# A change to a kernel

A Trainium2 kernel in raw Bass. Each change is traced through the code before it is run; then its result is given, and at the end why.

## The inputs

From the reference program:

~~~python
kernel_name = 'mk_seq_postln_d2_jaxref_r8_29ec37'
~~~

The reference program's inputs, by name, type and shape:

~~~text
L0_attn_resid_pre: float32 [8, 256, 128]
L0_attn_W_Q: float32 [16, 128, 64]
L0_attn_b_Q: float32 [16, 64]
L0_attn_W_K: float32 [16, 128, 64]
L0_attn_b_K: float32 [16, 64]
L0_attn_W_V: float32 [16, 128, 64]
L0_attn_b_V: float32 [16, 64]
L0_attn_W_O: float32 [16, 64, 128]
L0_attn_b_O: float32 [128]
L0_attn_ln1_w: float32 [128]
L0_attn_ln1_b: float32 [128]
L0_attn_ln2_w: float32 [128]
L0_attn_ln2_b: float32 [128]
L0_ffn_Wr: float32 [128, 16]
L0_ffn_br: float32 [16]
L0_ffn_W1: float32 [16, 128, 256]
L0_ffn_b1: float32 [16, 256]
L0_ffn_W2: float32 [16, 256, 128]
L0_ffn_b2: float32 [16, 128]
L1_attn_W1: float32 [1, 128]
L1_attn_b1: float32 [128]
L1_attn_W2: float32 [256, 128]
L1_ffn_wqkv: float32 [2, 128, 1536]
L1_ffn_q_scale: float32 [2, 64]
L1_ffn_k_scale: float32 [2, 64]
L1_ffn_wo: float32 [2, 512, 128]
L1_ffn_ln_g: float32 [2, 128]
L1_ffn_ln_b: float32 [2, 128]
L1_ffn_w1: float32 [2, 128, 682]
L1_ffn_b1: float32 [2, 682]
L1_ffn_w2: float32 [2, 341, 128]
L1_ffn_b2: float32 [2, 128]
~~~

## The kernel

This version passes the check below. Parts that the changes do not touch are left out, as marked.

~~~python
import concourse.bass as bass
from concourse import mybir
from contextlib import ExitStack
F32 = mybir.dt.float32
BF16 = mybir.dt.bfloat16
I32 = mybir.dt.int32
ALU = mybir.AluOpType
ACT = mybir.ActivationFunctionType
AX = mybir.AxisListType
P = 128
D = 128
B, S = 8, 256
TB = S // P
NT = B * TB
CH = 4
NC = NT // CH
EPS = 1e-5
H0, DH = 16, 64
PAIRS0 = H0 // 2
SLOTS = B * PAIRS0
WCOLS = 3 * P + 2
NE, HE = 16, 256
KE = HE // P
EROWS = NT * P
TILES = 2 * NT + NE - 1
XB = 6
UP_BANKS, DOWN_BANKS = (2, 3, 6), (4, 5, 7)
WROW = HE + KE
# ... lines 29 to 39 left out
def build_program(nc, A, out):
    with ExitStack() as ctx:
# ... lines 42 to 53 left out
        batch_rows = sb("batch_rows", [P, B])
# ... lines 55 to 62 left out
        steps = sb("steps", [P, TILES])
# ... lines 64 to 67 left out
        w_qkv0 = sb("w_qkv0", [P, PAIRS0, WCOLS])
        w_o0 = sb("w_o0", [P, PAIRS0, D])
# ... lines 70 to 111 left out
        xT = sb("xT", [P, NT * P])
# ... lines 113 to 121 left out
        qkv_in, wo_in, bias_in = sem("qkv_in"), sem("wo_in"), sem("bias_in")
        const_ready = sem("const_ready")
# ... lines 124 to 126 left out
        phase_done = sem("phase_done")
        def apart(eng):
            eng.wait_ge(const_ready, 1)
        def c_count(c, which):
            return min(2 * c + 3, 2 * NC) if which else max(2 * c, 1)
        def end_phase(eng, n):
            eng.drain().then_inc(phase_done, 1)
            eng.wait_ge(phase_done, 4 * n)
        rows_var, rows_rstd, a_xn, a_tr = (sem(n) for n in ("rows_var", "rows_rstd", "a_xn", "a_tr"))
        xn = x3
        bv_wide = acc[:, 0:PAIRS0, :]
        bv_ready = sem("bv_ready")
        bo_ready = sem("bo_ready")
        wst = [from_scratch(WCOLS) for i in range(4)]
        xst = [from_scratch(S) for i in range(4)]
# ... lines 142 to 146 left out
        xsum = from_scratch(B)
        vtot = from_scratch(PAIRS0 * (P + 2))
        outside = sb("outside", [P, SLOTS * 2])
        outsideT = sb("outsideT", [P, P])
        vout = sb("vout", [P, B, D])
# ... lines 152 to 157 left out
        zfill = sb("zfill", [P, NE * EROWS * D // (SLOTS * P)])
        d_fill = sem("d_fill")
        xd = nc.dram_tensor("routed_in", (NE * EROWS, D), F32, kind="Internal").ap()
        xd_fill = xd.rearrange("(g p r) d -> p g (r d)", g=SLOTS, p=P)
        staged = [sem(f"b_staged{i}") for i in range(4)]
        (b_zero, b_qk, b_qksb, b_v, b_vsb, b_s, b_nb, b_e, b_r, b_p, b_t0, b_t1, b_pt0, b_pt1, b_z, b_zsb) = (
# ... lines 164 to 169 left out
        def later(count):
            return not isinstance(count, int) or count > 0
        def run_slots(eng, slot):
# ... lines 173 to 175 left out
            with eng.Fori(0, (full[1] - full[0]) // 4) as i:
# ... lines 177 to 195 left out
        (c_x0, c_top, c_o, c_mid, c_u, c_var, c_rstd, c_x1, c_xtps, c_xt, c_lg, c_sub, c_exp, c_comb,
# ... lines 197 to 200 left out
        w1all = from_big(NE, WROW)
        w2all = from_big(NE, KE, D)
# ... lines 203 to 213 left out
        past = from_scratch(TILES, NE)
        tile_e = from_scratch(TILES)
        tile_c = from_scratch(TILES)
        tile_j = from_scratch(TILES)
# ... lines 218 to 222 left out
        tile_ei = sb("tile_ei", [1, TILES], I32)
        tile_row = sb("tile_row", [1, TILES], I32)
        xtile = [from_scratch(D) for i in range(XB)]
        xtT = [from_scratch(P) for i in range(3)]
        w1s = [from_scratch(WROW) for i in range(3)]
        gE = [from_scratch(KE, P) for i in range(3)]
        otile = [from_scratch(D) for i in range(4)]
        base = x0
        od = nc.dram_tensor("routed_out", (TILES * P, D), F32, kind="Internal").ap()
        x_tile = [sem(f"x_tile{i}") for i in range(XB)]
        o_tile = [sem(f"o_tile{i}") for i in range(4)]
        SELECTED, PLACED, MAPPED, RETURNS = 1, 2, 3, 4
        (d_w, d_b1, d_route, d_rank, d_sent, d_tr, d_xT, d_up, d_g, d_down, d_out) = (
            sem(f"d_{n}") for n in ("w", "b1", "route", "rank", "sent", "tr", "xT", "up", "g", "down", "out"))
# ... lines 237 to 255 left out
        def batch_live(b):
            return 0 <= b < B
        def run_batches(eng, batch):
            for b in range(-3, B):
# ... lines 260 to 270 left out
        hT = two(from_scratch, S)
# ... lines 272 to 286 left out
        hg = from_scratch(3, S)
        UNITS = LAYERS * B
        (f_xc, f_xT, f_hT, f_qk, f_sq, f_rot, f_add, f_ss, f_rk, f_kn, f_rq, f_rq8, f_vps, f_v, f_tr, f_trs,
         f_s, f_nb, f_e, f_p, f_r, f_pp, f_vm, f_t, f_pt0, f_pt1, f_z, f_zsb, f_wo, f_xm, f_sh, f_var, f_rstd, f_hn,
         f_h2ps, f_h2, f_g, f_a, f_gl, f_hg, f_w2, f_x, f_wqk, f_wv, f_wwo, f_wf1, f_wf2) = (
             sem(f"f_{n}") for n in (
                 "xc", "xT", "hT", "qk", "sq", "rot", "add", "ss", "rk", "kn", "rq", "rq8", "vps", "v", "tr",
                 "trs", "s", "nb", "e", "p", "r", "pp", "vm", "t", "pt0", "pt1", "z", "zsb", "wo", "xm", "sh", "var", "rstd",
                 "hn", "h2ps", "h2", "g", "a", "gl", "hg", "w2", "x", "wqk", "wv", "wwo", "wf1", "wf2"))
        layer_in = sem("layer_in")
        h_out = sem("h_out")
        def live(m):
            return not isinstance(m, int) or 0 <= m < UNITS
        def hidden_bank(half_, c):
            return bank(7)[0:FCH[c][1], c * S:(c + 1) * S] if c < 2 else bank(6)[0:FCH[c][1], half_ * S:(half_ + 1) * S]
        def layer1_load(load, la, parts):
            if "qk" in parts:
                load(wqkv1[:, 0:2 * INNER], A["L1_ffn_wqkv"][la, :, 0:2 * INNER])
            if "v" in parts:
                load(wqkv1[:, 2 * INNER:], A["L1_ffn_wqkv"][la, :, 2 * INNER:])
            if "o" in parts:
                load(wo1[:], A["L1_ffn_wo"][la].rearrange("(a p) d -> p a d", p=P))
            if "f1" in parts:
                load(wf1[:], A["L1_ffn_w1"][la])
            if "f2" in parts:
                load(wf2[:, 0:2, :], A["L1_ffn_w2"][la, 0:256, :].rearrange("(c p) d -> p c d", p=P))
                load(wf2[0:HID - 256, 2, :], A["L1_ffn_w2"][la, 256:HID, :])
                load(wf2[HID - 256:HID - 255, 2, :], A["L1_ffn_b2"][la:la + 1, :])
        def one(name):
            return A[name].rearrange("(a d) -> a d", a=1)
        def run_steps(eng, step, after=None):
            full = (2, UNITS - 4)
            for n in range(-3, full[0]):
                step(n, n % 2)
            with eng.Fori(0, (full[1] - full[0]) // 2) as i:
                for s in range(2):
                    step(i * 2 + (full[0] + s), s)
            for n in range(full[1], UNITS + 2):
                step(n, n % 2)
                if after:
                    after(n - full[1])
            if after:
                after(2 * NC - 2)
                after(2 * NC - 1)
        out_sem = sem("out_sem")
        N_ROWS = (6, 17)
        block = ctx.enter_context(nc.Block())
        @block.sync
        def _(sp_):
            sp_.dma_start(x0[:], A["L0_attn_resid_pre"].rearrange("b (t p) d -> p (b t) d", p=P)).then_inc(x_in, 16)
            sp_.wait_ge(rows_zero, 1)
            for r, src_ in ((R_LN1W, one("L0_attn_ln1_w")), (R_LN1B, one("L0_attn_ln1_b")), (R_CB1, one("L1_attn_b1"))):
                sp_.dma_start(vrows[0][r:r + 1, :], src_).then_inc(rows_in[0], 16)
            for r, name in ((R_BQ, "Q"), (R_BK, "K"), (R_BV, "V")):
                sp_.dma_start(vrows[0][r:r + PAIRS0, :], A[f"L0_attn_b_{name}"].rearrange("(a two) k -> a (two k)", two=2)
                              ).then_inc(rows_in[0], 16)
            for j, name in enumerate("QKV"):
                for h in range(2):
                    o = j * P + h * DH
                    sp_.dma_start(w_qkv0[:, :, o:o + DH],
                                  A[f"L0_attn_W_{name}"].rearrange("(a two) d k -> two d a k", two=2)[h]).then_inc(qkv_in, 16)
            sp_.dma_start(w_o0[:], A["L0_attn_W_O"].rearrange("h k d -> (h k) d").rearrange("(a p) d -> p a d", p=P)
                          ).then_inc(wo_in, 16)
            sp_.dma_start(bo_all[:], A["L0_attn_b_O"].partition_broadcast(P)).then_inc(bias_in, 16)
            sp_.dma_start(ln2b[:], A["L0_attn_ln2_b"].partition_broadcast(P)).then_inc(bias_in, 16)
            sp_.wait_ge(rows_zero, 2)
            def rows(r, n, src, w=P):
                sp_.dma_start(vrows[1][r:r + n, 0:w], src).then_inc(rows_in[1], 16)
            rows(R_B1, NE * KE, A["L0_ffn_b1"].rearrange("e (k p) -> (e k) p", p=P))
            for la in range(LAYERS):
                rows(R_LV + LV * la, 1, A["L1_ffn_ln_g"][la:la + 1, :])
                rows(R_LV + LV * la + 1, 1, A["L1_ffn_ln_b"][la:la + 1, :])
                for half in range(2):
                    for c, (o, w) in enumerate(FCH):
                        rows(R_LV + LV * la + 2 + 3 * half + c, 1,
                             A["L1_ffn_b1"][la:la + 1, half * HID + o:half * HID + o + w], w)
            def load(dst, src):
                sp_.dma_start(dst, src).then_inc(w_in, 16)
            load(ln2w[:], A["L0_attn_ln2_w"].partition_broadcast(P))
            load(w_r[:], A["L0_ffn_Wr"])
            load(br[:], A["L0_ffn_br"].partition_broadcast(P))
            load(b2e[:], A["L0_ffn_b2"])
            load(w1c[:], A["L1_attn_W1"].rearrange("a d -> (a d)").partition_broadcast(P))
            load(w2c[:], A["L1_attn_W2"].rearrange("(a p) d -> p a d", p=P))
            load(tab[:], A["tables"].rearrange("j (t p) k -> p j t k", p=P))
            for j, name in enumerate(("q", "k")):
                load(qks[:, j], A[f"L1_ffn_{name}_scale"].rearrange("a b -> (a b)").partition_broadcast(P)
                     .rearrange("p (a b) -> p a b", a=LAYERS))
            layer1_load(load, 0, ("qk", "v", "o", "f1", "f2"))
            sp_.wait_ge(phase_done, 4)
            sp_.wait_ge(qkv_in, 6 * 16)
            sp_.wait_ge(b_zero, 1)
            def stage(b, a, g, s):
                if later(g - 3):
                    sp_.wait_ge(b_v, g - 3)
                    sp_.wait_ge(b_qksb, g - 3)
                sp_.dma_start(wst[s][:], w_qkv0[:, a, :]).then_inc(staged[s], 16)
                sp_.dma_start(xst[s][:], xT[:, bass.ds(b * S, S)]).then_inc(staged[s], 16)
                sp_.dma_start(xd_fill[:, bass.ds(g, 1), :].rearrange("p a n -> p (a n)"), zfill[:]).then_inc(d_fill, 16)
            for a in range(PAIRS0):
                stage(0, a, a, a % 4)
            with sp_.Fori(1, B) as b:
                with sp_.Fori(0, PAIRS0 // 4) as pp:
                    for r in range(4):
                        stage(b, pp * 4 + r, b * PAIRS0 + pp * 4 + r, r)
            sp_.wait_ge(c_o, NC)
            sp_.dma_start(w1all[:, :, 0:HE], A["L0_ffn_W1"].rearrange("e d h -> d e h")).then_inc(d_w, 16)
            for k in range(KE):
                sp_.dma_start(w2all[:, :, k, :], A["L0_ffn_W2"].rearrange("e (k p) d -> k p e d", p=P)[k]
                              ).then_inc(d_w, 16)
            sp_.wait_ge(d_route, MAPPED)
            rows_of = [sp_.value_load(tile_row[0:1, j:j + 1]) for j in range(TILES)]
            sp_.wait_ge(d_sent, 2 * NT * 16)
            def fetch(j):
                if j >= XB:
                    sp_.wait_ge(d_tr, j - XB + 1)
                sp_.dma_start(xtile[j % XB], xd[bass.ds(rows_of[j], P), :]).then_inc(x_tile[j % XB], 16)
            def put(j):
                sp_.wait_ge(d_out, j + 1)
                sp_.dma_start(od[j * P:(j + 1) * P, :], otile[j % 4]).then_inc(o_tile[j % 4], 16)
            for j in range(TILES + XB):
                if j < TILES:
# ... lines 409 to 415 stand in the diff
            n_in = [32]
            def second(dst, src_):
                sp_.dma_start(dst, src_).then_inc(layer_in, 16)
                n_in[0] += 16
            for ready in (f_wqk, f_wv, f_wwo, f_wf1, f_wf2):
                sp_.sem_inc(ready, B)
            sp_.wait_ge(f_rot, 4 * B)
            second(rotc[:], rot[:, 1])
            layer1_load(second, 1, ("qk",))
            sp_.wait_ge(layer_in, n_in[0])
            sp_.sem_inc(f_wqk, B)
            sp_.wait_ge(f_vps, 2 * B)
            layer1_load(second, 1, ("v",))
            sp_.wait_ge(layer_in, n_in[0])
            sp_.sem_inc(f_wv, B)
            sp_.wait_ge(f_wo, B)
            layer1_load(second, 1, ("o",))
            sp_.wait_ge(layer_in, n_in[0])
            sp_.sem_inc(f_wwo, B)
            sp_.wait_ge(f_hg, B)
            second(lv[:], vec[:, R_LV + LV:R_LV + 2 * LV])
            layer1_load(second, 1, ("f1",))
            sp_.wait_ge(layer_in, n_in[0])
            sp_.sem_inc(f_wf1, B)
            sp_.wait_ge(f_w2, B)
            layer1_load(second, 1, ("f2",))
            sp_.wait_ge(layer_in, n_in[0])
            sp_.sem_inc(f_wf2, B)
            outc = out.rearrange("b (t p) d -> p (b t) d", p=P)
            for c in range(NC):
                sp_.wait_ge(h_out, c + 1)
                sp_.dma_start(outc[:, c * CH:(c + 1) * CH, :], x5[:, c * CH:(c + 1) * CH, :]).then_inc(out_sem, 16)
            sp_.wait_ge(out_sem, 16 * NC)
        @block.gpsimd
        def _(pool):
            pool.memset(mhalf[:], -0.5)
            pool.memset(least[:], 1e-24)
            pool.memset(onecol[:], 1.0)
            pool.memset(ident[:], 0.0)
            pool.memset(causal[:], 1.0)
            pool.memset(band[:], 0.0)
            pool.memset(shift[:], 0.0)
            pool.memset(carry[:], 0.0)
            pool.memset(batch_rows[:], 1.0)
            pool.drain()
            pool.affine_select(out=ident[:], in_=ident[:], compare_op=ALU.not_equal, fill=1.0, base=0,
                               pattern=[[-1, P]], channel_multiplier=1)
            pool.affine_select(out=causal[:], in_=causal[:], compare_op=ALU.is_ge, fill=0.0, base=0,
                               pattern=[[-1, P]], channel_multiplier=1)
            pool.affine_select(out=band[:], in_=band[:], compare_op=ALU.is_ge, fill=NEG, base=0,
                               pattern=[[0, TB], [-1, P]], channel_multiplier=1)
            pool.affine_select(out=shift[:], in_=shift[:], compare_op=ALU.not_equal, fill=1.0, base=1,
                               pattern=[[-1, P]], channel_multiplier=1)
            pool.affine_select(out=carry[:], in_=carry[:], compare_op=ALU.not_equal, fill=1.0,
                               base=-(P - 1), pattern=[[-1, P]], channel_multiplier=1)
            pool.drain()
            pool.affine_select(out=band[:], in_=band[:], compare_op=ALU.is_ge, fill=NEG, base=WIN,
                               pattern=[[0, TB], [1, P]], channel_multiplier=-1)
            pool.drain()
            pool.memset(band[0:WIN, 1, WIN:P], 0.0)
            pool.drain()
            pool.affine_select(out=band[0:WIN, 1, WIN:P], in_=band[0:WIN, 1, WIN:P], compare_op=ALU.is_ge, fill=NEG,
                               base=0, pattern=[[1, WIN]], channel_multiplier=-1)
            pool.tensor_copy(identb[:], ident[:])
            pool.affine_select(out=batch_rows[:], in_=batch_rows[:], compare_op=ALU.is_ge, fill=0.0, base=0,
                               pattern=[[-H0, B]], channel_multiplier=1)
            pool.drain()
            pool.affine_select(out=batch_rows[:], in_=batch_rows[:], compare_op=ALU.is_ge, fill=0.0, base=H0 - 1,
                               pattern=[[H0, B]], channel_multiplier=-1)
            pool.memset(lower[:], 1.0)
            pool.memset(ones[:], 1.0)
            pool.memset(within[:], 1.0)
            pool.iota(ebase[:], [[EROWS, NE]], base=0, channel_multiplier=0, allow_small_or_imprecise_dtypes=True)
            pool.iota(steps[:], [[1, TILES]], base=0, channel_multiplier=0, allow_small_or_imprecise_dtypes=True)
            pool.drain()
            pool.memset(within[:, :, 0], 0.0)
            pool.affine_select(out=lower[:], in_=lower[:], compare_op=ALU.is_ge, fill=0.0, base=-1,
                               pattern=[[1, P]], channel_multiplier=-1)
            pool.drain().then_inc(const_ready, 1)
            for c in range(NC):
                pool.wait_ge(rows_var, c + 1)
                pool.tensor_tensor(rstd[:, c, :], ve[:, c, :], mhalf[:, 0:CH], ALU.pow).then_inc(rows_rstd, 1)
            end_phase(pool, 1)
            pool.wait_ge(bo_ready, 1)
            pool.wait_ge(bias_in, 32)
            def bias_add(c):
                y = x0[:, c * CH:(c + 1) * CH, :]
                pool.tensor_tensor(x3[:, c * CH:(c + 1) * CH, :], y, bo_all[:].unsqueeze(1).to_broadcast([P, CH, D]),
                                   ALU.add)
            def ln2_add(c):
                y = x0[:, c * CH:(c + 1) * CH, :]
                return pool.tensor_tensor(y, y, ln2b[:].unsqueeze(1).to_broadcast([P, CH, D]), ALU.add)
            def normalise(g, s, t):
                pool.wait_ge(b_r, g * 2 + t + 1)
                n = P if t == 0 else S
                y = pr[s][:, t, :, 0:n]
                pool.tensor_tensor(y, y, rs[s][:, t, :].unsqueeze(2).to_broadcast([P, 2, n]), ALU.mult).then_inc(b_p, 1)
            def outside_probs(g, s):
                pool.tensor_tensor(outside[:, bass.ds(g * 2, 2)], pr[s][:, 0, :, P], rs[s][:, 0, :], ALU.mult)
            def slot(g, r, q):
                s = r % 2
                if isinstance(g, int) and g in (-4, -3):
                    bias_add(2 * g + 8)
                    bias_add(2 * g + 9)
                    pool.drain()
                if slot_live(g + 2): normalise(g + 2, s, 0)
                if slot_live(g + 2): outside_probs(g + 2, s)
                if slot_live(g + 2): normalise(g + 2, s, 1)
                if isinstance(g, int) and g in (-1, 0, 1):
                    ln2_add(g + 1)
                if isinstance(g, int) and g == SLOTS - 1:
                    ln2_add(NC - 1)
                    pool.drain().then_inc(c_x0, 1)
            run_slots(pool, slot)
            end_phase(pool, 2)
            pool.memset(top2[:], -1.0)
            pool.drain().then_inc(c_top, 1)
            def ln_rstd(c, which):
                k = 2 * (c % 2) + which
                pool.tensor_tensor(rstd[:, k, :], ve[:, k, :], mhalf[:, 0:CH], ALU.pow).then_inc(c_rstd, 1)
            for q in range(NC + 1):
                if q < NC:
                    pool.wait_ge(c_mid, q + 1)
                    pool.tensor_tensor(uC[q % 2], mid[q % 2], x0[:, q * CH:(q + 1) * CH, :], ALU.add).then_inc(c_u, 1)
                    pool.wait_ge(c_var, c_count(q, 0))
                    ln_rstd(q, 0)
                if q >= 1:
                    pool.wait_ge(c_var, c_count(q - 1, 1))
                    ln_rstd(q - 1, 1)
            pool.wait_ge(d_route, PLACED)
            pool.wait_ge(d_fill, SLOTS * 16)
            for t in range(NT):
                for k in range(2):
                    pool.indirect_dma_start(out=xd, out_offset=bass.IndirectOffsetOnAxis(ap=sloti[:, k, t:t + 1], axis=0),
                                            in_=acc[:, t, :], in_offset=None).then_inc(d_sent, 16)
            pool.wait_ge(d_route, RETURNS)
            for i in range(4):
                pool.wait_ge(o_tile[i], 16 * len(range(i, TILES, 4)))
            def gather(b):
                for t in range(b * TB, (b + 1) * TB):
                    for k in range(2):
                        pool.indirect_dma_start(out=got[k][t], out_offset=None, in_=od,
                                                in_offset=bass.IndirectOffsetOnAxis(ap=backi[:, k, t:t + 1], axis=0)
# ... lines 559 to 564 stand in the diff
            def inverse_norm0(b):
                pool.wait_ge(e_mq, b + 1)
                pool.tensor_tensor(rn[b % 2][:], mq[b % 2][:], mhalf[:, 0:TB], ALU.pow).then_inc(e_rn, 1)
            def end_rstd(b):
                pool.wait_ge(e_yvar, b + 1)
                pool.tensor_tensor(rstd[:, 2 + b % 2, 0:TB], ve[:, 2 + b % 2, 0:TB], mhalf[:, 0:TB],
                                   ALU.pow).then_inc(e_yrstd, 1)
            def batch(b):
                if batch_live(b + 3): norm_rstd(b + 3)
                if batch_live(b): end_rstd(b)
                if batch_live(b + 3): inverse_norm0(b + 3)
# ... lines 576 to 586 stand in the diff
                if later(m):
                    pool.wait_ge(f_xT, m)
                apart(pool)
                pool.tensor_copy(xc[:], stream[:, bass.ds(m * TB, TB), :]).then_inc(f_xc, 1)
            def add_rot(m, s, i):
                j, t = 1 - i // 2, i % 2
                if later(m * 4 - 4):
                    pool.wait_ge(f_tr, m * 4 - 4)
                pool.wait_ge(f_rot, m * 4 + i + 1)
                pool.tensor_tensor(qk[s][t][:, j * INNER:(j + 1) * INNER], t1[i % 2], t2[i % 2],
                                   ALU.add).then_inc(f_add, 1)
            def inverse_norm(m, j):
                pool.wait_ge(f_ss, m * 2 + 2 - j)
                if j == 0 and later(m):
                    pool.wait_ge(f_rq8, m)
                o = rqk[:, :, j * H1:(j + 1) * H1]
                pool.tensor_tensor(o, ss[:, :, j * H1:(j + 1) * H1], half, ALU.pow).then_inc((f_rq, f_rk)[j], 1)
            def scale_keys(m, s):
                pool.drain()
                if live(m - 1):
                    values_there(m - 1)
                for t in range(TB):
                    kk = qk[s][t][:, INNER:].rearrange("p (h k) -> p h k", h=H1)
                    last = pool.tensor_tensor(kk, kk, rqk[:, t, H1:].unsqueeze(2).to_broadcast([P, H1, DH]), ALU.mult)
                last.then_inc(f_kn, 1)
            def ln_rstd(m):
                pool.wait_ge(f_var, m + 1)
                pool.tensor_tensor(rstd[:, 0, 0:TB], ve[:, 0, 0:TB], mhalf[:, 0:TB], ALU.pow).then_inc(f_rstd, 1)
            def normalise1(m, a):
                pool.wait_ge(f_r, m * 2 + a // 2 + 1)
                pool.tensor_tensor(p1[a % 2], p1[a % 2], rs1[a % 2].unsqueeze(3).to_broadcast([P, 2, TB, P]),
                                   ALU.mult).then_inc(f_pp, 1)
            def values_there(m):
                pool.wait_ge(f_v, m * 2 + 2)
                if later(m * 4 - 4):
                    pool.wait_ge(f_z, m * 4 - 4)
            def window_values(s):
                pool.tensor_copy(vmid[s][0:WIN, :], v1[s][0:WIN, 1, :])
                pool.drain()
                pool.tensor_copy(vmid[s][WIN:P, :], v1[s][WIN:P, 0, :])
                pool.drain().then_inc(f_vm, 1)
            def step(n, s):
                if live(n): normalise1(n, 1)
                if live(n - 1): ln_rstd(n - 1)
                if live(n + 2): add_rot(n + 2, s, 0)
                if live(n + 3): copy_x(n + 3)
                if live(n + 2): add_rot(n + 2, s, 1)
                if live(n + 2): inverse_norm(n + 2, 1)
                if live(n): normalise1(n, 3)
                if live(n + 2): scale_keys(n + 2, s)
                elif live(n + 1): values_there(n + 1)
                if live(n + 1): window_values(1 - s)
                if live(n + 2): add_rot(n + 2, s, 2)
                if live(n + 2): add_rot(n + 2, s, 3)
                if live(n + 2): inverse_norm(n + 2, 0)
            def end_rstd1(k):
                if k % 2 == 0:
                    return
                c = k // 2
                pool.wait_ge(rows_var, NC + c + 1)
                pool.tensor_tensor(rstd[:, 2 + c % 2, :], ve[:, 2 + c % 2, :], mhalf[:, 0:CH],
                                   ALU.pow).then_inc(rows_rstd, 1)
            run_steps(pool, step, end_rstd1)
        @block.scalar
        def _(act):
            act.wait_ge(vec_ps, 1)
            act.activation(vec[:, 0:R_B1], bank(7)[:, 0:R_B1], ACT.Copy)
            act.drain()
            act.activation(w_qkv0[:, :, 3 * P], vec[:, R_BQ:R_BQ + PAIRS0], ACT.Copy, scale=DH ** -0.5)
            act.activation(w_qkv0[:, :, 3 * P + 1], vec[:, R_BK:R_BK + PAIRS0], ACT.Copy)
            act.activation(bv_wide, vec[:, R_BV:R_BV + PAIRS0].unsqueeze(2).to_broadcast([P, PAIRS0, P]),
                           ACT.Copy).then_inc(bv_ready, 1)
            for c in range(NC):
                act.wait_ge(a_tr, c + 1)
                act.activation(xT[:, c * CH * P:(c + 1) * CH * P], bank(c), ACT.Identity,
                               scale=vec[:, R_LN1W:R_LN1W + 1], bias=vec[:, R_LN1B:R_LN1B + 1])
            end_phase(act, 1)
            def qk_out(g, r):
                s = r % 2
                act.wait_ge(b_qk, g + 1)
                if later(g - 1):
                    act.wait_ge(b_s, g - 1)
                act.activation(qT[s][:], bank(6)[:, 0:S], ACT.Identity, bias=wst[r][:, 3 * P:3 * P + 1],
                               scale=DH ** -0.5)
                act.activation(kT[s][:], bank(6)[:, S:2 * S], ACT.Identity,
                               bias=wst[r][:, 3 * P + 1:3 * P + 2]).then_inc(b_qksb, 1)
            def expo(g, s, t):
                act.wait_ge(b_nb, g + 1)
                if later(g - 1):
# ... lines 676 to 681 left out
            def probs_out(g):
                act.wait_ge(b_t0, g + 1)
                if later(g):
# ... lines 685 to 697 left out
            act.wait_ge(c_o, NC)
            act.activation(w1all[:, :, HE:WROW], vec[:, R_B1:R_B1 + NE * KE].rearrange("p (e k) -> p e k", k=KE),
                           ACT.Copy).then_inc(d_b1, 1)
            for c in range(NC):
                act.wait_ge(c_xtps, c + 1)
                act.activation(xT[:, c * CH * P:(c + 1) * CH * P], bank(4 + c % 2), ACT.Copy).then_inc(c_xt, 1)
# ... lines 704 to 710 left out
            for c in range(NC):
                comb_out(c)
            def gelu(j):
# ... lines 714 to 716 left out
                for kt in range(KE):
                    last = act.activation(gE[j % 3][:, kt, :], bank(UP_BANKS[j % 3])[:, kt * P:(kt + 1) * P], ACT.Gelu,
                                          bias=w1s[j % 3][:, HE + kt:HE + kt + 1])
                last.then_inc(d_g, 1)
            for j in range(TILES):
# ... lines 722 to 756 left out
            act.wait_ge(const_ready, 2)
            def shift_in(m, s):
                act.wait_ge(f_xT, m + 1)
                if later(m - 1):
                    act.wait_ge(f_vps, m * 2 - 2)
                act.activation(hT[s][0:64, :], bank(5)[0:64, 0:S], ACT.Copy)
                act.activation(hT[s][64:P, 1:S], bank(5)[64:P, 0:S - 1], ACT.Copy).then_inc(f_hT, 1)
            def square(m, i):
                act.wait_ge(f_qk, m * 4 + i + 1)
                if later(m * 4 + i - 1):
                    act.wait_ge(f_rot, m * 4 + i - 1)
                act.activation(sq1[i % 2], bank(4), ACT.Square).then_inc(f_sq, 1)
            def value_out(m, s, t):
                act.wait_ge(f_vps, m * 2 + t + 1)
                if later(m * 4 - 4):
                    act.wait_ge(f_z, m * 4 - 4)
                act.activation(v1[s][:, t, :], bank(4 + t), ACT.Copy).then_inc(f_v, 1)
            def turned_out(m, s, u):
                act.wait_ge(f_tr, m * 4 + u + 1)
                if later(m * 4 - 4):
# ... lines 777 to 783 left out
            def expo(m, s, a):
                act.wait_ge(f_nb, m * 4 + a + 1)
                if later(m * 4 + a - 1):
# ... lines 787 to 798 left out
            def z_out(m, s, a):
                act.wait_ge(f_z, m * 4 + a + 1)
                if later(m - 1):
# ... lines 802 to 808 left out
            def gelus(m):
                act.wait_ge(f_g, m + 1)
                if later(m):
# ... lines 812 to 841 left out
        def _(pe):
            pe.wait_ge(const_ready, 1)
            pe.wait_ge(rows_in[0], 16 * N_ROWS[0])
            pe.transpose(bank(7)[:, 0:P], vrows[0][:], ident[:]).then_inc(vec_ps, 1)
            for c in range(NC):
# ... lines 847 to 853 left out
            for a in range(PAIRS0):
                mm = pe.matmul(bank(5)[:, 0:D], bv_wide[:, a, :], w_o0[:, a, :],
                               start=(a == 0), stop=(a == PAIRS0 - 1))
            mm.then_inc(bo_ps, 1)
            pe.wait_ge(b_zero, 1)
            pe.wait_ge(qkv_in, 6 * 16)
            pe.wait_ge(outside_dve, XSUM)
            for a in range(PAIRS0):
                mm = pe.matmul(bank(4)[:, a * B:(a + 1) * B], w_qkv0[:, a, 2 * P:3 * P], xsum, start=True, stop=True)
            mm.then_inc(outside_pe, 1)
            def values_out():
                pe.wait_ge(outside_dve, VDIAG)
                for a in range(PAIRS0):
                    mm = pe.matmul(bank(5)[:, 0:D], vtot[:, a * P:(a + 1) * P], w_o0[:, a, :],
                                   start=(a == 0), stop=(a == PAIRS0 - 1))
                mm.then_inc(outside_pe, 1)
            def project(g, r, turn):
                pe.wait_ge(staged[r], (turn + 1) * 32)
                if later(g):
                    pe.wait_ge(b_qksb, g)
                for j in range(2):
                    mm = pe.matmul(bank(6)[:, j * S:(j + 1) * S], wst[r][:, j * P:(j + 1) * P], xst[r][:],
                                   start=True, stop=True)
                mm.then_inc(b_qk, 1)
            def project_v(g, r):
                if isinstance(g, int) and g == 0:
                    pe.wait_ge(outside_dve, VOUT)
                if later(g - 1):
                    pe.wait_ge(b_pt0, g - 1)
                    pe.wait_ge(b_pt1, g - 1)
                if later(g):
                    pe.wait_ge(b_vsb, g)
                for t in range(TB):
                    mm = pe.matmul(v_bank(t), xst[r][:, t * P:(t + 1) * P], wst[r][:, 2 * P:3 * P],
                                   start=True, stop=True, skip_group_check=True)
                mm.then_inc(b_v, 1)
            def scores(g, s):
                pe.wait_ge(b_qksb, g + 1)
                if later(g - 1):
# ... lines 893 to 907 left out
            def values(g, r):
                pe.wait_ge(b_pt0, g + 1)
                pe.wait_ge(b_pt1, g + 1)
                if later(g):
# ... lines 912 to 928 left out
            def attn_out0(c):
                if c >= 2:
                    pe.wait_ge(c_mid, c - 1)
                else:
                    pe.wait_ge(b_qksb, SLOTS)
                    pe.wait_ge(b_zsb, (CH // TB * PAIRS0, SLOTS)[c])
                for t in range(CH):
                    b, o = (c * CH + t) // TB, (t % TB) * P
                    for a in range(PAIRS0):
                        mm = pe.matmul(bank(6 + c % 2)[:, t * P:(t + 1) * P], zT[:, b * PAIRS0 + a, o:o + P],
                                       w_o0[:, a, :], start=(a == 0), stop=(t % TB == 1 and a == PAIRS0 - 1))
# ... lines 940 to 943 left out
                mm.then_inc(c_o, 1)
# ... lines 945 to 960 left out
            for c in range(2, NC):
                attn_out0(c)
            def logits(c):
                pe.wait_ge(c_xt, c + 1)
                for t in range(c * CH, (c + 1) * CH):
                    mm = pe.matmul(bank(2)[:, t * NE:(t + 1) * NE], xT[:, t * P:(t + 1) * P], w_r[:],
                                   start=True, stop=True)
                mm.then_inc(c_lg, 1)
            for c in range(NC):
# ... lines 970 to 972 left out
            logits(NC - 1)
# ... lines 974 to 988 left out
            pe.wait_ge(d_route, SELECTED)
# ... lines 990 to 993 left out
            for c in range(NC + 1):
                if c < NC:
# ... lines 996 to 998 left out
            def turn_tile(j):
                pe.wait_ge(x_tile[j % XB], 16 * (j // XB + 1))
                if j >= 2:
                    pe.wait_ge(d_xT, j - 1)
                pe.transpose(bank(j % 2)[:, 0:P], xtile[j % XB], ident[:]).then_inc(d_tr, 1)
            def up(j):
# ... lines 1005 to 1007 left out
                for kt in range(KE):
# ... lines 1009 to 1011 left out
            def down(j):
                pe.wait_ge(d_g, j + 1)
                if j >= 3:
                    pe.wait_ge(d_out, j - 2)
                for kt in range(KE):
                    mm = pe.matmul(bank(DOWN_BANKS[j % 3])[:, 0:D], gE[j % 3][:, kt, :],
                                   w2all[:, bass.ds(experts[j], 1), kt, :], start=(kt == 0), stop=(kt == KE - 1))
                mm.then_inc(d_down, 1)
            pe.wait_ge(d_route, MAPPED)
            experts = [pe.value_load(tile_ei[0:1, j:j + 1]) for j in range(TILES)]
            pe.wait_ge(d_w, 3 * 16)
            pe.wait_ge(c_acc, NC)
# ... lines 1024 to 1026 left out
            for j in range(TILES):
                if j + 2 < TILES:
                    turn_tile(j + 2)
                if j + 1 < TILES:
                    up(j + 1)
                down(j)
            pe.wait_ge(d_out, TILES)
# ... lines 1034 to 1073 left out
            pe.wait_ge(const_ready, 2)
            def turn_x(m):
                pe.wait_ge(f_xc, m + 1)
                if later(m):
                    pe.wait_ge(f_hT, m)
                if later(m - 1):
# ... lines 1080 to 1083 left out
            def project1(m, s, i):
# ... lines 1085 to 1087 left out
                if later(m * 4 + i):
                    pe.wait_ge(f_rot, m * 4 + i)
                if i == 1 and later(m):
                    pe.wait_ge(f_v, m * 2 - 1)
                j, t = 1 - i // 2, i % 2
                pe.matmul(bank(4), hT[s][:, t * P:(t + 1) * P], wqkv1[:, j * INNER:(j + 1) * INNER],
                          start=True, stop=True).then_inc(f_qk, 1)
            def project_v(m, s, t):
# ... lines 1096 to 1098 left out
                else:
                    if later(m):
# ... lines 1101 to 1103 left out
                pe.matmul(bank(4 + t), hT[s][:, t * P:(t + 1) * P], wqkv1[:, 2 * INNER:],
# ... lines 1105 to 1125 left out
            def scores1(m, s, a):
                if a % 2 == 0:
                    pe.wait_ge(f_trs, m * 4 + a + 2)
                if later(m * 4 + a):
# ... lines 1130 to 1148 left out
            def turn_probs1(m, a):
                pe.wait_ge((f_p, f_pp)[a % 2], m * 2 + a // 2 + 1)
                if later(m * 4 + a - 1):
# ... lines 1152 to 1168 left out
            def attn_out(m, s):
                pe.wait_ge(f_wwo, m + 1)
                pe.wait_ge(f_zsb, m * 4 + 4)
                if later(m):
# ... lines 1173 to 1190 left out
            def hidden(m, half_):
                if half_ == 1:
                    pe.wait_ge(f_wf1, m + 1)
                    pe.wait_ge(f_h2, m + 1)
                    pe.wait_ge(f_x, m + B)
# ... lines 1196 to 1201 left out
            def ffn_out(m):
                pe.wait_ge(f_wf2, m + 1)
                pe.wait_ge(f_hg, m + 1)
                for t in range(TB):
                    for c in range(3):
                        w = P if c < 2 else HID - 255
                        mm = pe.matmul(bank(7)[:, t * P:(t + 1) * P], hg[0:w, c, t * P:(t + 1) * P],
# ... lines 1209 to 1242 left out
        def _(dve):
# ... lines 1244 to 1259 left out
            for c in range(NC + 1):
                if c < NC:
# ... lines 1262 to 1267 left out
            dve.memset(zfill[:], 0.0)
            for s in range(2):
                dve.memset(scores_of(s)[:, :, P:S], 0.0)
            dve.drain().then_inc(b_zero, 1)
# ... lines 1272 to 1274 left out
            dve.tensor_reduce(xsum, xT[:].rearrange("p (b t n) -> p b t n", b=B, t=TB)[:, :, 1, :], AX.X, ALU.add
# ... lines 1276 to 1279 left out
            for h in range(2):
                rows = slice(h * DH, (h + 1) * DH)
                dve.tensor_copy(vtot[rows].rearrange("p (a n) -> p a n", n=P + 2)[:, :, h:h + P - 2:H0],
                                bank(4)[rows, 0:PAIRS0 * B].rearrange("p (a b) -> p a b", a=PAIRS0))
# ... lines 1284 to 1289 left out
            def inverse_sums(g, s, t):
                dve.wait_ge(b_e, g * 2 + t + 1)
                if later(g - 1):
                    dve.wait_ge(b_p, g * 2 - 2)
                dve.reciprocal(rs[s][:, t, :], sm[s][:, 2 * t:2 * t + 2]).then_inc(b_r, 1)
            def probs_out(g):
                dve.wait_ge(b_t1, g + 1)
                if later(g):
# ... lines 1298 to 1310 left out
            def v_out(g, r):
                dve.wait_ge(b_v, g + 1)
                if later(g - 3):
                    dve.wait_ge(b_z, g - 3)
                dve.tensor_copy(vS[r][:], psum[:, 4:6, 3 * P:4 * P]).then_inc(b_vsb, 1)
            def slot(g, r, q):
# ... lines 1317 to 1325 left out
                if isinstance(g, int) and g == -3:
                    dve.wait_ge(outside_pe, VPROJ)
                    dve.tensor_tensor(vout[:], bank(5)[:, 0:D].unsqueeze(1).to_broadcast([P, B, D]),
                                      batch_rows[:].unsqueeze(2).to_broadcast([P, B, D]), ALU.mult).then_inc(outside_dve, 1)
# ... lines 1330 to 1342 left out
            def mid_stats(c):
                dve.wait_ge(c_o, c + 1)
# ... lines 1345 to 1364 left out
            for c in range(NC):
                if c + 1 < NC:
# ... lines 1367 to 1370 left out
            post_apply(NC - 1)
            bc = lambda v: v.unsqueeze(2).to_broadcast([P, NT, NE])
            dve.wait_ge(c_top, 1)
            dve.wait_ge(c_lg, NC)
# ... lines 1375 to 1399 left out
            dve.drain().then_inc(d_route, 1)
# ... lines 1401 to 1424 left out
            dve.drain().then_inc(d_route, 1)
# ... lines 1426 to 1434 left out
            dve.tensor_scalar(tile_j[0:1, :], cum[0:1, NE - 1:NE].to_broadcast([1, TILES]), -1.0, None, ALU.add)
# ... lines 1436 to 1438 left out
            c1 = cum[0:1, :].unsqueeze(1).to_broadcast([1, TILES, NE])
            dve.tensor_tensor(past[0:1], c1, tile_j[0:1, :].unsqueeze(2).to_broadcast([1, TILES, NE]), ALU.is_le)
# ... lines 1441 to 1454 left out
            dve.tensor_copy(tile_row[:], tile_c[0:1, :])
            dve.drain().then_inc(d_route, 1)
# ... lines 1457 to 1470 left out
            dve.drain().then_inc(d_route, 1)
# ... lines 1472 to 1480 left out
            for c in range(NC):
# ... lines 1482 to 1485 left out
            dve.wait_ge(d_b1, 1)
            dve.wait_ge(d_w, 3 * 16)
            experts = [dve.value_load(tile_ei[0:1, j:j + 1]) for j in range(TILES)]
            def take_weights(j):
                if j >= 3:
                    dve.wait_ge(d_g, j - 2)
                dve.tensor_copy(w1s[j % 3], w1all[:, bass.ds(experts[j], 1), :].rearrange("p a n -> p (a n)"))
            def take_tile(j):
                dve.wait_ge(d_tr, j + 1)
# ... lines 1495 to 1497 left out
            def out_tile(j):
                dve.wait_ge(d_down, j + 1)
                if j >= 4:
                    dve.wait_ge(o_tile[j % 4], 16 * (j // 4))
                dve.tensor_copy(otile[j % 4], bank(DOWN_BANKS[j % 3])[:, 0:D]).then_inc(d_out, 1)
# ... lines 1503 to 1505 left out
            for j in range(1, TILES + 2):
                if j < TILES:
# ... lines 1508 to 1510 left out
                if j + 1 < TILES:
# ... lines 1512 to 1562 left out
            dve.wait_ge(const_ready, 2)
            dve.sem_inc(f_x, B)
            def rotate(m, i):
                j, t = 1 - i // 2, i % 2
                dve.wait_ge(f_sq, m * 4 + i + 1)
                if i % 2 == 0 and later(m):
# ... lines 1569 to 1571 left out
                if later(m * 4 + i - 1):
# ... lines 1573 to 1595 left out
            def normalise1(m, a):
                k = a % 2
                dve.wait_ge(f_e, m * 4 + a + 1)
                if a % 2:
                    if later(m * 2 + a // 2):
# ... lines 1601 to 1609 left out
            def residual_mid(m, s):
                dve.wait_ge(f_wo, m + 1)
                dve.tensor_tensor(xm[s][:], stream[:, bass.ds(m * TB, TB), :],
                                  bank(6)[:, 0:S].rearrange("p (t d) -> p t d", t=TB), ALU.add).then_inc(f_xm, 1)
            def residual_out(m, s):
                dve.wait_ge(f_w2, m + 1)
                dve.tensor_tensor(stream[:, bass.ds(m * TB + NT, TB), :], xm[s][:],
# ... lines 1617 to 1624 left out
            def gate(m):
                dve.wait_ge(f_a, m + 1)
                if later(m):
                    dve.wait_ge(f_w2, m)
                for c, (o, w) in enumerate(FCH):
                    last = dve.scalar_tensor_tensor(hg[0:w, c, :], hidden_bank(0, c), lv[0:w, 2 + c:3 + c],
# ... lines 1631 to 1653 left out
            def finish(k):
                c = k // 2
                x5c = x5[:, c * CH:(c + 1) * CH, :]
                if k % 2:
                    dve.wait_ge(rows_rstd, NC + c + 1)
# ... lines 1659 to 1666 left out
_INS = ['L0_attn_resid_pre', 'L0_attn_W_Q', 'L0_attn_b_Q', 'L0_attn_W_K', 'L0_attn_b_K', 'L0_attn_W_V',
        'L0_attn_b_V', 'L0_attn_W_O', 'L0_attn_b_O', 'L0_attn_ln1_w', 'L0_attn_ln1_b', 'L0_attn_ln2_w',
        'L0_attn_ln2_b', 'L0_ffn_Wr', 'L0_ffn_br', 'L0_ffn_W1', 'L0_ffn_b1', 'L0_ffn_W2', 'L0_ffn_b2',
# ... lines 1670 to 1685 left out
def kernel(**inputs):
# ... lines 1687 to 1690 left out
    arrays, A = {}, {}
    for name in _INS + ["tables"]:
        a = rotary_tables() if name == "tables" else np.ascontiguousarray(inputs[name])
        arrays[f"in_{name}"] = a
        A[name] = nc.dram_tensor(f"in_{name}", a.shape, mybir.dt.from_np(a.dtype), kind="ExternalInput").ap()
    out = nc.dram_tensor("out_0", (B, S, D), F32, kind="ExternalOutput").ap()
    build_program(nc, A, out)
    r = run_bass_kernel_spmd(nc, [arrays], core_ids=[0])
    return r.results[0]["out_0"]
~~~

## The check

Each version is built for the chip and then run in the instruction-level simulator with its race detector on. The run must end, and the outputs must be finite and agree with the reference within bounds. A version can fail by a data race, a semaphore race, a deadlock, NaN or inf, wrong values, a read of memory that it has not written, or a refusal by the build. The simulator fills memory that was never written with NaN and refuses most reads of bytes that still belong to an earlier tile.

## Change 1, to the kernel above

~~~diff
--- before.py
+++ after.py
@@ -409,7 +409,7 @@
                     fetch(j)
                 if j >= XB:
                     put(j - XB)
-            sp_.wait_ge(phase_done, 12)
+            sp_.wait_ge(d_b1, 1)
             sp_.dma_start(lv[:], vec[:, R_LV:R_LV + LV]).then_inc(layer_in, 16)
             sp_.dma_start(rotc[:], rot[:, 0]).then_inc(layer_in, 16)
             sp_.wait_ge(layer_in, 32)
@@ -559,6 +559,11 @@
                                                 ).then_inc(got_in[b % 6], 16)
             gather(0)
             gather(1)
+            for s in range(2):
+                pool.memset(hT[s][64:P, 0:1], 0.0)
+                pool.drain()
+            pool.memset(hg[64:P, 2, :], 1.0)
+            pool.drain().then_inc(const_ready, 1)
             def norm_rstd(b):
                 pool.wait_ge(e_var, b + 1)
                 pool.tensor_tensor(rstd[:, b % 2, 0:TB], ve[:, b % 2, 0:TB], mhalf[:, 0:TB], ALU.pow).then_inc(e_rstd, 1)
@@ -576,11 +581,6 @@
                 if batch_live(b + 5): gather(b + 5)
             run_batches(pool, batch)
             end_phase(pool, 3)
-            for s in range(2):
-                pool.memset(hT[s][64:P, 0:1], 0.0)
-                pool.drain()
-            pool.memset(hg[64:P, 2, :], 1.0)
-            pool.drain().then_inc(const_ready, 1)
             half = mhalf[:].rearrange("p (t h) -> p t h", t=TB)
             def copy_x(m):
                 pool.wait_ge(f_x, m + 1)
~~~

### Trace

1. The hunks in order.
 - SP, after the tile loop: `sp_.wait_ge(phase_done, 12)` becomes `sp_.wait_ge(d_b1, 1)`. It guards two DMAs, `lv` from `vec` and `rotc` from `rot[:, 0]`, both on `layer_in`.
 - Pool, after `gather(1)`: two memsets of `hT[s][64:P, 0:1]`, one of `hg[64:P, 2, :]`, drains, and one increment of `const_ready`.
 - Pool, after `end_phase(pool, 3)`: the same block is removed.

2. Can the new SP wait hang? `d_b1` is incremented once, by ACT's `activation(w1all[:, :, HE:WROW], vec[...])`, after `act.wait_ge(c_o, NC)`. DVE also has `dve.wait_ge(d_b1, 1)` before its first `take_weights`. SP reaches the new wait after `put(TILES - 1)`, which needs `d_out` at `TILES`; with NT = 16 and NE = 16, TILES = 47. DVE could not give 47 without passing `d_b1`, so the wait is met already.

3. Is `vec` written before SP's DMA reads columns `R_LV` on? The activation counted by `d_b1` reads `vec[:, R_B1:R_B1 + NE * KE]`, so that part is filled by then. The copy that fills the later columns is left out. Its place ahead of this read, perhaps in the same copy, would cover `R_LV`; this cannot be settled from the text.

4. Is `rot` complete, and are `lv` and `rotc` free? Their definitions and the writer of `rot` are left out. What SP holds is `d_out >= 47`. `out_tile(46)` on DVE follows `down(46)` on PE, which follows `gelu(46)` on ACT through `d_g`. Work before those points is therefore behind SP. Only work in the combine stage, formerly covered by `phase_done` 12, loses its order. No printed line puts a producer of `rot` or a user of the destinations there.

5. Do other SP waits lose a guard? The next are `layer_in` 32, then five `sem_inc(ready, B)`, then `f_rot` at 4 * B. The increments only give first-layer permits, and those weights were loaded at the start. PE's gate `f_xc` for layer 1 comes from Pool after `end_phase(pool, 3)`. `n_in` starts at 32, so later `layer_in` targets are unchanged.

6. Who can still use the bytes of `hT` and `hg` when Pool writes them early? Both come from `from_scratch`, as do `xtile`, `xtT`, `w1s`, `gE` and `otile`. Pool first waits for every `o_tile[i]` at `16 * len(range(i, 47, 4))`: 192, 192, 192, 176. Those DMAs have landed, so all 47 `put` transfers are done. Each needed `d_out`, hence `d_down`, `d_g`, the up matmul, the transpose and the fetch. Reads of all five tile groups are finished; that suspicion closes.

7. The combine stage is the remaining neighbour. `gather(0)` and `gather(1)` write `got[k][t]` by DMA and may be in flight during the memsets, and DVE may be working on early batches. If `got` or a combine buffer shared bytes with column 0 of `hT` or chunk 2 of `hg`, a race would follow. The placement of `got`, `mq`, `rn` and any scratch restart is left out. `base = x0` shows one combine operand outside scratch; the rest stays open.

8. Do the constants survive until use? `shift_in` writes `hT[s][64:P, 1:S]` and `hT[s][0:64, :]`, never column 0 of the upper half. `gate` writes `hg[0:w, c, :]` after the phase; the chunk 2 row at `HID - 255` bounds comes from the ones. Program order per engine is kept: gate follows DVE's `const_ready` 2.

9. `const_ready` reaches 2 earlier. Its waits are at 1 (`apart`, PE at start) and at 2 (PE, ACT, DVE before the last phase). Pool gives 1 at the start and 2 here, each after a drain, so the two increments are ordered and each threshold has one meaning. No wait for 2 is needed by Pool itself. The barrier still has four engines: 4 * 3 = 12. Pool reaches it after its memsets, so each peer that passes it finds them done.

10. Operands: Pool memsets start at partition 64 in SBUF, which is the same form as before. The first `drain` separates the two `hT` memsets, and the last one covers `hg` before the increment. The Trainium skill's GPSIMD page warns that Pool cores are not ordered with each other; no Pool instruction here reads what another wrote.

11. Forecast: counts, deadlock and lifetime of the FFN tiles all close. The riskiest new access is the early memset of `hT` and `hg`; the full `o_tile` waits close it against the tile loop, while overlap with combine buffers rests on omitted placements. No printed line shows a conflict, so a pass is the likelier result, with a data race as the alternative.

Verdict before the run: it passes the check (chance of passing: 62 in 100).

### Result

The version passed the check. It also gave the right result on a Trainium2 chip.

## Why change 1 passed

A near version deadlocked:

~~~text
DeadlockException: Deadlock detected!
simulate(): machine quiescent with 30 timeline(s) still parked — deadlock:
  core 0 I-1006: parked on SemWait { wait: SyncWait { sync_type: semaphore, id: 127, ant_name: Some("b_qk"), wait_mode: sem_ge_imm, wait_value: Some(1), wait_reg: None }, receive_overhead_ns: 8 }
  core 0 I-104: parked on SemWait { wait: SyncWait { sync_type: semaphore, id: 171, ant_name: Some("d_b1"), wait_mode: sem_ge_imm, wait_value: Some(1), wait_reg: None }, receive_overhead_ns: 0 }
  core 0 I-212: parked on SemWait { wait: SyncWait { sync_type: semaphore, id: 134, ant_name: Some("b_r"), wait_mode: sem_ge_imm, wait_value: Some(1), wait_reg: None }, receive_overhead_ns: 35 }
[cut]
~~~

From that version to this one:

~~~diff
--- before.py
+++ after.py
@@ -374,4 +374,40 @@
                      .rearrange("p (a b) -> p a b", a=LAYERS))
             layer1_load(load, 0, ("qk", "v", "o", "f1", "f2"))
+            sp_.wait_ge(phase_done, 4)
+            sp_.wait_ge(qkv_in, 6 * 16)
+            sp_.wait_ge(b_zero, 1)
+            def stage(b, a, g, s):
+                if later(g - 3):
+                    sp_.wait_ge(b_v, g - 3)
+                    sp_.wait_ge(b_qksb, g - 3)
+                sp_.dma_start(wst[s][:], w_qkv0[:, a, :]).then_inc(staged[s], 16)
+                sp_.dma_start(xst[s][:], xT[:, bass.ds(b * S, S)]).then_inc(staged[s], 16)
+                sp_.dma_start(xd_fill[:, bass.ds(g, 1), :].rearrange("p a n -> p (a n)"), zfill[:]).then_inc(d_fill, 16)
+            for a in range(PAIRS0):
+                stage(0, a, a, a % 4)
+            with sp_.Fori(1, B) as b:
+                with sp_.Fori(0, PAIRS0 // 4) as pp:
+                    for r in range(4):
+                        stage(b, pp * 4 + r, b * PAIRS0 + pp * 4 + r, r)
+            sp_.wait_ge(c_o, NC)
+            sp_.dma_start(w1all[:, :, 0:HE], A["L0_ffn_W1"].rearrange("e d h -> d e h")).then_inc(d_w, 16)
+            for k in range(KE):
+                sp_.dma_start(w2all[:, :, k, :], A["L0_ffn_W2"].rearrange("e (k p) d -> k p e d", p=P)[k]
+                              ).then_inc(d_w, 16)
+            sp_.wait_ge(d_route, MAPPED)
+            rows_of = [sp_.value_load(tile_row[0:1, j:j + 1]) for j in range(TILES)]
+            sp_.wait_ge(d_sent, 2 * NT * 16)
+            def fetch(j):
+                if j >= XB:
+                    sp_.wait_ge(d_tr, j - XB + 1)
+                sp_.dma_start(xtile[j % XB], xd[bass.ds(rows_of[j], P), :]).then_inc(x_tile[j % XB], 16)
+            def put(j):
+                sp_.wait_ge(d_out, j + 1)
+                sp_.dma_start(od[j * P:(j + 1) * P, :], otile[j % 4]).then_inc(o_tile[j % 4], 16)
+            for j in range(TILES + XB):
+                if j < TILES:
+                    fetch(j)
+                if j >= XB:
+                    put(j - XB)
             sp_.wait_ge(d_b1, 1)
             sp_.dma_start(lv[:], vec[:, R_LV:R_LV + LV]).then_inc(layer_in, 16)
~~~

SP's `wait_ge(d_b1, 1)` could most easily have broken. The semaphore has one printed increment, on ACT behind `act.wait_ge(c_o, NC)`. `c_o` comes from PE, which needs `b_qksb` at SLOTS. That comes from ACT after `b_qk`, and PE gives `b_qk` only after `pe.wait_ge(staged[r], (turn + 1) * 32)`. SP alone issues the `staged` DMAs, so it must issue them before waiting for `d_b1`.

In this version it does. The tile loop also ends with `put(TILES - 1)`, which waits for `d_out` at 47. DVE passes its own `dve.wait_ge(d_b1, 1)` before that, so SP's wait is already met.

The near version lacks everything from `sp_.wait_ge(phase_done, 4)` to the last `put`. I-104 parked on `d_b1`, likely SP's wait; I-1006 on `b_qk` at 1, likely ACT in `qk_out`; I-212 on `b_r` at 1, likely Pool in `normalise`. They fit a chain of waits that ends at the missing `stage` DMAs: the diff shows no place where the near version issues them, so `staged` never rises and the stall would remain even without the `d_b1` wait. The rule follows from the code: the issuer's own work that an increment depends on must be issued, and above the issuer's wait for that increment.

The moved memsets follow all `o_tile` waits, so finished tile reads precede them. Their distance from combine buffers rests on left-out placements; the race-checked run and the right result on the chip support it.

The trace in hindsight. The forecast was right. Step 2 decided the wait: `d_out` at 47 implies that DVE passed `d_b1`. Recounted, TILES is 2 * 16 + 16 - 1 = 47, and the `o_tile` targets are 192, 192, 192 and 176, as step 6 says. Steps 3, 4 and 7 rested on left-out lines: the copy that fills `vec` from `R_LV`, the writer of `rot`, some users of `lv` and the users of `rotc`, and the scratch placement against `got`. The simulator found no race or unwritten read there, and the chip gave the right result; neither shows which left-out line gives the protection.

To carry over. When a queue's phase wait is replaced by another semaphore, trace that semaphore's increment back through the engines and check that everything it needs from the waiting queue is issued above the wait. For initialising writes moved earlier into reused scratch, check the last reads of the old tiles against the waits that precede the writes.
